# A change to a kernel

A Trainium2 kernel in raw Bass. Each change is traced through the code before it is run; then its result is given, and at the end why.

## The inputs

The reference program's inputs, by name, type and shape:

~~~text
x: float32 [1, 1024, 128]
ctx_768: float32 [1, 6404, 96]
L0_xattn_Wq: float32 [128, 128]
L0_xattn_bq: float32 [128]
L0_xattn_Wk: float32 [96, 128]
L0_xattn_bk: float32 [128]
L0_xattn_Wv: float32 [96, 128]
L0_xattn_bv: float32 [128]
L0_ffn_Wg: float32 [8, 128]
L0_ffn_ln_scale: float32 [8, 128]
L0_ffn_ln_bias: float32 [8, 128]
L0_ffn_W1: float32 [8, 128, 32]
L0_ffn_b1: float32 [8, 32]
L0_ffn_W2: float32 [8, 32, 128]
L0_ffn_b2: float32 [8, 128]
L1_xattn_Wq: float32 [128, 512]
L1_xattn_Wk: float32 [96, 512]
L1_xattn_Wv: float32 [96, 512]
L1_xattn_Wo: float32 [512, 128]
L1_xattn_bo: float32 [128]
L1_ffn_gw: float32 [128, 32]
L1_ffn_gb: float32 [32]
L1_ffn_w1: float32 [32, 128, 64]
L1_ffn_b1: float32 [32, 64]
L1_ffn_w3: float32 [32, 128, 64]
L1_ffn_b3: float32 [32, 64]
L1_ffn_w2: float32 [32, 64, 128]
L1_ffn_b2: float32 [32, 128]
L1_ffn_sw1: float32 [128, 128]
L1_ffn_sb1: float32 [128]
L1_ffn_sw3: float32 [128, 128]
L1_ffn_sb3: float32 [128]
L1_ffn_sw2: float32 [128, 128]
L1_ffn_sb2: float32 [128]
~~~

## The kernel

This version passes the check below. Parts that the changes do not touch are left out, as marked.

~~~python
from contextlib import ExitStack
import concourse.bass as bass
from concourse import mybir
F32 = mybir.dt.float32
F32R = mybir.dt.float32r
BF16 = mybir.dt.bfloat16
U32 = mybir.dt.uint32
ALU = mybir.AluOpType
ACT = mybir.ActivationFunctionType
AX = mybir.AxisListType.X
P = 128
TOK = 1024
# ... lines 13 to 16 left out
CD = 96
KT = 126
TILES = 51
# ... lines 20 to 25 left out
HEADS = 8
HD = 64
# ... lines 28 to 47 left out
FIRST_PAIRS, FIRST_KP = ((0, 1), (2, 3), (6, 7)), 4
GT = 4
GROUPS_H = -(-TILES // GT)
STEPS = TT // 2
TWO_STEPS = GROUPS_H // 2 * STEPS
FIRST_STEPS = TWO_STEPS + STEPS
KEYS_AT = (3, 6, 8, 10, 13, 15, 18, 20, 22, 24)
QUERIES_FIRST = (16, 21)
LOWEST = -3.0e38
EARLY = (3, 3, 5)
# ... lines 58 to 66 left out
RING = 16
AHEAD = RING - 1
PROBS = 2 * GT
LAST_ROWS = KEYS - (TILES - 1) * KT
def group_tiles(c):
    return min(GT, TILES - c * GT)
def rows_of(t):
    return LAST_ROWS if t == TILES - 1 else KT
def block_tiles(b):
    return range(b * GT, b * GT + group_tiles(b))
def projected_in(h, b):
    group = GROUPS_H * h + b + AHEAD
    return group if group < GROUPS_H * HEADS else None
def group_parts(g):
    n = group_tiles(g % GROUPS_H)
# ... lines 82 to 90 left out
def key_bank(g):
    return FIRST_KP + g % 2 if g < EARLY[0] else FIRST_KP
def steps_in(h, b):
    group = GROUPS_H * h + b + AHEAD - 1
    if group >= GROUPS_H * HEADS:
        return [], [], []
    steps = [group * STEPS + i for i in range(STEPS)]
    middle = [GROUPS_H * STEPS + b] if h == 0 and b < STEPS else []
# ... lines 99 to 103 left out
def by_vector(h, t):
    return h == HEADS - 1 or t % GT == GT - 1
def vector_done(h, t):
    before = h * (TILES // GT)
    return before + (max(t, 1) if h == HEADS - 1 else (t + 1) // GT)
def vector_adds(h, t):
    before = h * (TILES // GT)
    return before + (max(t, 1) if h == HEADS - 1 else t // GT + 1)
def build_program(nc, x, ctx_rows, ctx_t, a_wq, a_bq, a_wkt, a_bk, a_wv, a_bv,
# ... lines 113 to 116 left out
    with ExitStack() as ctx:
# ... lines 118 to 126 left out
        ps = ctx.enter_context(nc.psum_tensor("ps", [P, 8, HALF], F32))
# ... lines 128 to 154 left out
        wv1_f = v_mem[0:CD, 2 * TOK:2 * TOK + HEADS * HD]
# ... lines 156 to 159 left out
        in_x, in_a, in_wv, in_f0, in_c, in_f1 = (sem(f"in_{n}") for n in ("x", "a", "wv", "f0", "c", "f1"))
# ... lines 161 to 169 left out
        a_q, a_qsb, a_qhi, a_qlo, a_rows, a_chi, a_clo, a_wvs, a_qcopy, a_acczero, a_o, a_out, a_rsum, a_x = (
# ... lines 171 to 178 left out
        ring_rows = sem("ring_rows")
        c_qproj, c_qhi, c_qlo, c_qlow, c_kp, c_khi, c_kfull = (
            sem(f"c_{n}") for n in ("qproj", "qhi", "qlo", "qlow", "kp", "khi", "kfull"))
        a_ones = sem("a_ones")
        c_klo_first, c_klo = sem("c_klo_first"), sem("c_klo")
# ... lines 184 to 210 left out
        pmax, pmin, qmax, qmin, keep = (over_ctx(TT, GROUPS) for _ in range(5))
        x3_t = over_ctx(TOK)
        with ExitStack() as first:
# ... lines 214 to 223 left out
            wv1_hi = sb_a("wv1_hi", [P, HEADS * HD], F32R)
# ... lines 225 to 254 left out
        rows_hi, rows_lo = (w[0:KT, 0:CH * P].rearrange("p (j c) -> p j c", j=CH)[:, :, 0:CD + 1] for w in (wv1_hi, wv1_lo))
        with ExitStack() as second:
            def sb_b(name, shape, dt=F32):
                return second.enter_context(nc.sbuf_tensor(name, shape, dt))
            ring = sb_b("ring", [P, RING, GT, 2, KT], F32R)
# ... lines 260 to 263 left out
            chunk_max = sb_b("chunk_max", [P, 2, TT, GROUPS_H])
# ... lines 265 to 289 left out
        def f32(ap):
            return ap.bitcast(F32)
# ... lines 292 to 295 left out
        def context_lo(eng, first, end, done):
            part = slice(first, end)
            eng.wait_ge(a_chi, (end - 1) // CHUNKS + 1)
            eng.tensor_tensor(keys_hl[0:CD, part, 1, :], ctx_f.rearrange("p (n k) -> p n k", k=KT)[:, part, :],
                              f32(keys_hl[0:CD, part, 0, :]), ALU.subtract).then_inc(done, 1)
# ... lines 301 to 305 left out
        def _(sp):
# ... lines 307 to 311 left out
            for q in range(CH):
                part = slice(q * CHUNKS * KT, (q + 1) * CHUNKS * KT)
                sp.dma_start(ctx_f[:, part], ctx_t[:, part]).then_inc(in_ctx[q], 16)
                if q == 0:
                    sp.dma_start(wv1_f, c_wv_in).then_inc(in_wv, 16)
# ... lines 317 to 345 left out
            def next_weights(h):
                sp.wait_ge(c_qproj, 2 * (h - 1))
                sp.dma_start(wq1[:, h % 2, :], c_wq_in[h]).then_inc(c_wq[h % 2], 16)
                sp.wait_ge(c_kp, GROUPS_H * (h - 1))
# ... lines 350 to 383 left out
        def _(pool):
# ... lines 385 to 401 left out
            pool.wait_ge(ln_out, TT)
            context_lo(pool, 0, CLO_FIRST, a_clo)
            pool.wait_ge(a_wvs, 1)
            pool.wait_ge(a_clo, 1)
            pool.tensor_tensor(wv1_lo[0:CD, :], wv1_f, f32(wv1_hi[0:CD, :]), ALU.subtract).then_inc(a_wvs, 1)
            pool.wait_ge(a_wvs, 2)
            context_lo(pool, CLO_FIRST, CHUNKS, a_clo)
            for q in range(1, CH):
                pool.wait_ge(a_clo, q + 1)
                context_lo(pool, q * CHUNKS, (q + 1) * CHUNKS, a_clo)
            pool.wait_ge(a_clo, CH + 1)
            pool.wait_ge(a_qhi, 2)
            pool.tensor_copy(q_shift[0:CD, :], f32(q_max[0:CD, :])).then_inc(a_qcopy, 1)
            pool.wait_ge(a_qcopy, 1)
            pool.tensor_copy(q_pad[0:CD, :], f32(q_max[0:CD, :])).then_inc(a_qcopy, 1)
            pool.wait_ge(a_qcopy, 2)
            pool.wait_ge(a_qlo, 1)
            pool.tensor_tensor(q_all[0:CD, :], q_raw, f32(q_max[0:CD, :]), ALU.subtract).then_inc(a_qlo, 1)
            pool.memset(f32(keys_hl[CD:P, :, 1, :]), 0.0).then_inc(a_rows, 1)
            pool.wait_ge(a_rows, 6)
            pool.memset(f32(keys_hl[CD:CD + 1, TILES - 1, 1, PAD_AT:KT]), 1.0).then_inc(a_rows, 1)
            pool.wait_ge(a_qlo, 2)
            with pool.Fori(0, CHUNKS) as g:
                k1 = pool.snap(g + 1)
                for j in range(CH):
                    pool.wait_ge(a_rhi[j], k1)
                    pool.wait_ge(a_lo[(j - 1) % CH], k1 if j else g)
                    pool.tensor_tensor(rows_lo[:, j, :], vslot[:, j, 0:CD + 1], f32(rows_hi[:, j, :]),
                                       ALU.subtract).then_inc(a_lo[j], 1)
            pool.wait_ge(attended[CH - 1], CHUNKS)
            pool.memset(f32(q_low[0:HD, :, :]), 0.0).then_inc(ring_rows, 1)
# ... lines 433 to 439 stand in the diff
                    pool.tensor_tensor(x_tok[:, :, :], x_tok[:, :, :], bo1[:, :].unsqueeze(1).to_broadcast([P, TT, D]),
                                       ALU.add).then_inc(c_bo, 1)
                    pool.wait_ge(c_bo, 1)
                if g == AHEAD - 1:
                    pool.memset(f32(ring[0:HD, g:RING, :, 1, :]), 0.0).then_inc(ring_rows, 1)
                    pool.wait_ge(ring_rows, 2 * g + 2)
                    pool.memset(f32(ring[0:TT, g:RING, :, 1, :]), 1.0).then_inc(ring_rows, 1)
                else:
# ... lines 448 to 453 stand in the diff
                    pool.wait_ge(ln_out, 2 * TT)
                pool.tensor_tensor(ring[HD:P, g, 0:n, 1, :], k_full[:, g % 2, 0:n, :], f32(ring[HD:P, g, 0:n, 0, :]),
                                   ALU.subtract).then_inc(c_klo_first, 1)
            def normalize(h):
                pool.wait_ge(c_turn, 80 * h + 80)
                pool.wait_ge(c_acc, h + 1)
                pool.tensor_tensor(acc[:, h % BATCH, :], acc[:, h % BATCH, :], spread_sums[:, h % 2, :],
                                  ALU.mult).then_inc(c_rden, 1)
            def queries_lo(h, half):
                raw = spread_sums[half * HD:(half + 1) * HD, (h + 1) % 2, :]
                pool.wait_ge(c_kept, queries_kept(h))
                if half == 0:
                    pool.wait_ge(c_qhi, 2 * h + 2)
                    hi = q_heads[0:HD, h % 3, cols(half)]
                else:
                    pool.wait_ge(c_qlow, h + 1)
                    hi = q_low[HD:P, h % 3, cols(half)]
                pool.tensor_tensor(q_heads[HD:P, h % 3, cols(half)], raw, f32(hi), ALU.subtract).then_inc(c_qlo, 1)
            for h in range(HEADS):
                sums = psums[:, h % 2, :]
                for t in range(1, TILES):
                    if t == 4 * GT + 2 and h:
                        pool.wait_ge(c_sum, adds_to(h, t - 1))
                        normalize(h - 1)
                        pool.wait_ge(c_rden, 2 * h)
                    if t in (8 * GT, 10 * GT) and h + 2 < HEADS:
                        half = (t // GT - 8) // 2
                        pool.wait_ge(c_sum, adds_to(h, t - 1))
                        queries_lo(h + 2, half)
                        pool.wait_ge(c_qlo, 2 * (h + 2) + half + 1)
                    n, r = TILES * h + t, rows_of(t)
                    width = HALF if by_vector(h, t) else TOK
                    pool.wait_ge(c_exped, 2 * n + 2)
                    if t == 1:
                        if h >= 2:
                            pool.wait_ge(c_sums, h - 1)
                        if h == 0:
                            pool.wait_ge(c_klo_first, AHEAD)
# ... lines 492 to 498 left out
                    pool.wait_ge(c_sum, adds_to(h, TILES - 1))
                    pool.wait_ge(c_sumd, vector_done(h, TILES - 1))
                    pool.tensor_tensor(sums[:, HALF:TOK], sums[:, HALF:TOK], psums_v[:, h % 2, :], ALU.add).then_inc(c_sum, 1)
            pool.wait_ge(c_attended, TILES * HEADS)
            pool.wait_ge(c_sum, adds_to(HEADS - 1, TILES - 1))
            pool.memset(f32(spread1[2 * E1:3 * E1, :, :]), 0.0).then_inc(g_b2, 1)
            pool.wait_ge(g_b2, 2)
            pool.tensor_tensor(b2_parts[2 * E1:3 * E1, :], b2_1[:, :], f32(b2_parts[0:E1, :]), ALU.subtract).then_inc(g_b2, 1)
            pool.wait_ge(g_b2, 3)
            for m in range(PAIRS1):
                pool.wait_ge(g_whi, m + 1)
                pool.tensor_tensor(w_parts[:, m % W_SLOTS, 1, :], pair_w[:, m, 0:2 * P], f32(w_parts[:, m % W_SLOTS, 0, :]),
                                   ALU.subtract).then_inc(g_wlo, 1)
        @block.scalar
        def _(act):
            def std_of(n, twice=False):
                act.wait_ge(ln_var, n + 1)
                if twice:
                    act.activation(std[:, :], mean_var[:, :, 1], ACT.Sqrt, bias=eps2_col[:, :],
                                   scale=1.0 + EPS).then_inc(ln_std, 1)
                else:
                    act.activation(std[:, :], mean_var[:, :, 1], ACT.Sqrt, bias=eps_col[:, :]).then_inc(ln_std, 1)
            def turned(n, dst):
                act.wait_ge(tr_psum, 2 * n + 1)
                act.copy(dst[:, 0:HALF], ps[:, 6, :]).then_inc(tr_act, 1)
            act.wait_ge(consts, 4)
            act.activation(first_std[:, :], zero_col[:, :], ACT.Sqrt, bias=eps_col[:, :])
            std_of(0)
            turned(0, xn_t)
            def context_hi(q):
                part = slice(q * CHUNKS, (q + 1) * CHUNKS)
                act.wait_ge(in_ctx[q], 16)
# ... lines 531 to 541 stand in the diff
                act.wait_ge(a_vproj[j], g + 1)
                if g:
                    act.wait_ge(a_vout[j], 16 * g)
                act.copy(v_stage[:, j, :], ps[0:KT, 4 + j, :]).then_inc(a_vevac[j], 1)
                if n in (1, 5):
                    context_hi(n // 4 + 1)
            act.activation(first_std[:, :], zero_col[:, :], ACT.Exp)
            def exp0(jj, kv, kp):
                act.wait_ge(a_padd[jj], kp)
                act.wait_ge(a_plo0[jj], kp)
                for half in range(2):
                    u = 2 * jj + half
                    act.wait_ge(scored[u], kv)
                    act.activation(probs0[:, jj, cols(half)], ps[0:KT, u, :], ACT.Exp, scale=float(D) ** -0.5)
            def exp0_hi(jj, kv, kp):
                for half in range(2):
                    u = 2 * jj + half
                    act.wait_ge((a_av0, attended)[half][(jj - 1) % CH], kv if jj else kp)
                    act.activation(p_hi[:, cols(half)], ps[0:KT, u, :], ACT.Exp,
                                   scale=float(D) ** -0.5).then_inc(exped[u], 1)
            def exp_tiles(k, k1, k2):
                exp0(1, k1, k)
                exp0_hi(0, k1, k)
                exp0(2, k1, k)
                exp0_hi(1, k1, k)
                if k2 is not None:
                    exp0(0, k2, k1)
                exp0_hi(2, k1, k)
            exp0(0, 1, 0)
            with act.Fori(0, CHUNKS - 1) as g:
                exp_tiles(g, act.snap(g + 1), act.snap(g + 2))
# ... lines 573 to 583 stand in the diff
                         ps[HD:P, key_bank(g), 0:n * KT].rearrange("p (n k) -> p n k", k=KT)).then_inc(c_kfull, 1)
            act.wait_ge(in_f0, 16 * 9)
            act.copy(spread0_r[:, :, :], spread0[:, :, :]).then_inc(f_w, 1)
            for j in range(CH):
                act.wait_ge(a_vout[j], 16 * CHUNKS)
            k_first(0)
            std_of(1, twice=True)
            for g in range(1, EARLY[0]):
                k_first(g)
            turned(1, xn_t)
            for g in range(EARLY[0], EARLY[1]):
                k_first(g)
            act.wait_ge(f_biassb, 1)
            for n in range(2 * G0):
                g, half = n // 2, n % 2
                if n == 2:
                    act.wait_ge(f_pe, PE_MASK)
                    for part in range(2):
                        ins = act.copy(mask_r[:, cols(part)], ps[0:E0, B_MASK[part], :])
                    ins.then_inc(f_masktsb, 1)
                act.wait_ge(f_pe, PE_HIDDEN[n])
                act.activation(hid0[:, g, cols(half)], ps[:, B_HIDDEN[n], :], ACT.Gelu, bias=hb0[:, g:g + 1]).then_inc(f_gelu, 1)
            for g in range(EARLY[1], EARLY[2] - 1):
                k_first(g)
            std_of(2)
            k_first(EARLY[2] - 1)
            turned(2, xn_t)
            def q_hi(h, half, bank):
                act.wait_ge(c_qproj, 2 * h + half + 1)
                act.copy(q_heads[:, h % 3, cols(half)], ps[:, bank, :]).then_inc(c_qhi, 1)
            def q_rows(h):
                act.wait_ge(c_qhi, 2 * h + 2)
                act.copy(q_low[HD:P, h % 3, :], f32(q_heads[0:HD, h % 3, :])).then_inc(c_qlow, 1)
            def k_hi_parts(g, bank):
                act.wait_ge(c_kp, g + 1)
                for part, tiles in group_parts(g):
                    for half in range(2):
                        ins = act.copy(ring[half * HD:(half + 1) * HD, g % RING, tiles, 0, :],
                                       ps[part * HD:(part + 1) * HD, bank, 0:(tiles.stop - tiles.start) * KT]
                                       .rearrange("p (n k) -> p n k", k=KT))
                ins.then_inc(c_khi, 1)
            def acc_out(h):
                act.wait_ge(c_attended, TILES * (h + 1))
                if h >= BATCH:
                    act.wait_ge(c_out, 1)
                act.copy(acc[:, h % BATCH, :], ps[:, B_ACC, :]).then_inc(c_acc, 1)
            def sums_out(h):
                act.wait_ge(c_sums, h + 1)
                act.copy(spread_sums[:, h % 2, :], ps[:, B_SUMS[h], :]).then_inc(c_kept, 1)
            def queries_out(h):
                act.wait_ge(c_qproj, 2 * h + 2)
                if h >= 3:
                    act.wait_ge(c_rden, 2 * (h - 2))
                act.copy(spread_sums[:, (h + 1) % 2, :], ps[:, B_QUERIES, :]).then_inc(c_kept, 1)
            def queries_hi(h, low):
                act.wait_ge(c_kept, queries_kept(h))
                for half in range(2):
                    dst = q_low[HD:P, h % 3, cols(half)] if low else q_heads[0:HD, h % 3, cols(half)]
                    ins = act.copy(dst, spread_sums[half * HD:(half + 1) * HD, (h + 1) % 2, :])
                    if not low:
                        ins.then_inc(c_qhi, 1)
                if low:
                    ins.then_inc(c_qlow, 1)
            for half in range(2):
                q_hi(0, half, FIRST_PAIRS[2][half])
            q_rows(0)
            for n in range(FIRST_STEPS):
                if n < TWO_STEPS:
                    first = FIRST_PAIRS[2 * n % 3][0]
                    act.wait_ge(c_max, 4 * n + 2)
                    if n >= 2:
# ... lines 655 to 661 stand in the diff
            act.activation(first_std[:, :], zero_col[:, :], ACT.Exp)
            def exps(h, t):
                n, r = TILES * h + t, rows_of(t)
                if t % GT == 0:
                    h0, t0 = divmod(n + len(block_tiles(t // GT)) - 1 - PROBS, TILES)
                    if h0 < 0:
                        act.wait_ge(c_klo_first, AHEAD)
                    else:
                        act.wait_ge(c_sum, adds_to(h0, t0))
                        if vector_done(h0, t0):
                            act.wait_ge(c_sumd, vector_done(h0, t0))
                for half in range(2):
                    u = 2 * n + half
                    act.wait_ge(c_scored, u + 1)
                    act.activation(probs[0:r, n % PROBS, cols(half)], ps[0:r, score_bank(t, half), :], ACT.Exp,
                                   scale=float(HD) ** -0.5).then_inc(c_exped, 1)
            for h in range(HEADS):
                for b in range(GROUPS_H):
                    if b == 0 and h:
                        acc_out(h - 1)
                    for t in block_tiles(b):
                        exps(h, t)
                    g = projected_in(h, b)
                    if g is not None:
                        k_hi_parts(g, B_KEYS)
                    if b == 1 and h:
                        sums_out(h - 1)
                    if b == QUERIES_AT and h + 2 < HEADS:
                        queries_out(h + 2)
                    if b in (QUERIES_AT + 1, QUERIES_AT + 2) and h + 2 < HEADS:
                        queries_hi(h + 2, b == QUERIES_AT + 2)
            acc_out(HEADS - 1)
            def w_hi(m):
# ... lines 695 to 697 left out
                act.copy(w_parts[:, m % W_SLOTS, 0, :], pair_w[:, m, 0:2 * P]).then_inc(g_whi, 1)
            act.wait_ge(in_f1, 16 * 5)
            act.copy(spread1[0:2 * E1, :, :], spread_raw[0:2 * E1, :, :])
            for part in range(2):
                ins = act.copy(b2_parts[part * E1:(part + 1) * E1, :], b2_1[:, :])
# ... lines 703 to 708 left out
            act.copy(x_hi[:, 0:HALF], ps[:, B_TURN, :]).then_inc(g_xhi, 1)
            act.wait_ge(tr_psum, 8)
            act.copy(xn_t[:, HALF:TOK], ps[:, B_TURN + 1, :]).then_inc(tr_act, 1)
            act.copy(x_hi[:, HALF:TOK], ps[:, B_TURN + 1, :]).then_inc(g_xhi, 1)
# ... lines 713 to 723 left out
            def gates_out(half):
                for part in (0, 2):
                    act.copy(cw_parts[part * E1:(part + 1) * E1, cols(half)],
                             ps[0:E1, B_CHOICE + half, :]).then_inc(g_cwtsb, 1)
            for k in range(ITEMS):
                silu_of(k)
                if k < AHEAD_UP:
                    act.copy(gate_way[:, k, :], ps[:, UP_BANKS[up_set(k)][1], :]).then_inc(g_out, 1)
# ... lines 732 to 738 left out
        def _(dve):
            def layernorm(n, src, dst):
# ... lines 741 to 753 left out
                for t in range(TT):
                    dve.tensor_scalar(dst[:, t, :], src[:, t, :], mean_var[:, t, 0:1], rstd[:, t:t + 1],
                                      ALU.subtract, ALU.mult).then_inc(ln_out, 1)
# ... lines 757 to 791 left out
            def probs_lo(j, k1):
                for half in range(2):
                    dve.wait_ge(exped[2 * j + half], k1)
                    dve.tensor_tensor(p_lo[:, cols(half)], probs0[:, j, cols(half)], f32(p_hi[:, cols(half)]),
                                      ALU.subtract).then_inc((a_plo0, a_padd)[half][j], 1)
# ... lines 797 to 863 left out
            def q_lo(h, half, bank):
                dve.wait_ge(c_qhi, 2 * h + half + 1)
                q = q_heads[HD:P, h % 3, cols(half)]
                dve.tensor_tensor(q, ps[HD:P, bank, :], f32(q), ALU.subtract).then_inc(c_qlo, 1)
            def k_lo(g, bank):
                dve.wait_ge(c_khi, g + 1)
                for part, tiles in group_parts(g):
                    rows = slice(part * HD, (part + 1) * HD)
                    ins = dve.tensor_tensor(ring[HD:P, g % RING, tiles, 1, :],
                                            ps[rows, bank, 0:(tiles.stop - tiles.start) * KT]
                                            .rearrange("p (n k) -> p n k", k=KT),
                                            f32(ring[rows, g % RING, tiles, 0, :]), ALU.subtract)
                ins.then_inc(c_klo, 1)
            def maxima(step, count, banks):
                g, i = step // STEPS, 2 * (step % STEPS)
                h, c = divmod(g, GROUPS_H)
                dve.wait_ge(c_max, 2 * count + 2)
                dve.tensor_reduce(chunk_max[:, h % 2, i:i + 2, c], ps[:, banks[0]:banks[1] + 1, 0:group_tiles(c) * KT], AX,
                                  ALU.max).then_inc(c_reduced, 1)
            def row_maxima(h, count):
                dve.wait_ge(c_reduced, count)
                groups = chunk_max[:, h % 2, :, :] if h else chunk_max[:, 0, :, 0:GROUPS_H:2]
# ... lines 886 to 907 left out
                for half in range(2):
                    tiles = slice(half * (TT // 2), (half + 1) * (TT // 2))
                    ins = dve.tensor_tensor(x_tok[:, tiles, :],
                                            ps[:, PAIRS[1][half], :].rearrange("p (t d) -> p t d", d=D),
                                            x_tok[:, tiles, :], ALU.add)
                ins.then_inc(c_x, 1)
            def add_last_output():
                dve.wait_ge(c_rden, 2 * HEADS - 1)
                for t in range(TT):
                    u, half = divmod(t, 2)
                    t = half * (TT // 2) + u
                    dve.wait_ge(c_out, 3 + u // 2)
                    ins = dve.scalar_tensor_tensor(out=x_tok[:, t, :], in0=ps[:, LAST_OUT[u // 2][half], tile_cols(u)],
                                                   scalar=rden[:, t:t + 1], in1=x_tok[:, t, :], op0=ALU.mult, op1=ALU.add)
                ins.then_inc(c_x, 1)
            def first_maxima(n):
                dve.wait_ge(c_max, 4 * n + 4 if n < TWO_STEPS else 2 * (n + TWO_STEPS) + 2)
                c, i = 2 * (n // STEPS), 2 * (n % STEPS)
                if n >= TWO_STEPS:
                    first = FIRST_PAIRS[(n + TWO_STEPS) % 3][0]
                    dve.tensor_reduce(chunk_max[:, 0, i:i + 2, c], ps[:, first:first + 2, 0:group_tiles(c) * KT], AX,
                                      ALU.max).then_inc(c_reduced, 1)
                else:
                    dve.wait_ge(c_over, n + 1)
                    for half in range(2):
                        extra = beyond[:, n % 2, half, :]
                        dve.tensor_tensor_reduce(out=extra, in0=ps[:, FIRST_PAIRS[(2 * n + 1) % 3][half], 0:GT * KT], in1=extra,
                                                 scale=1.0, scalar=LOWEST, op0=ALU.add, op1=ALU.max,
                                                 accum_out=chunk_max[:, 0, i + half, c:c + 1]).then_inc(c_reduced, 1)
            for half in range(2):
                dve.wait_ge(c_qhi, half + 1)
# ... lines 939 to 946 stand in the diff
            shift(0, B_AUX)
            def add_rows(h, t):
                n, r = TILES * h + t, rows_of(t)
                first = 1 if h == HEADS - 1 else GT - 1
                sums, new = psums_v[:, h % 2, :], probs[0:KT, n % PROBS, HALF:TOK]
                dve.wait_ge(c_exped, 2 * n + 2)
                if t > first:
                    dve.wait_ge(c_sumd, vector_adds(h, t) - 1)
                    dve.tensor_tensor(sums[0:r, :], sums[0:r, :], new[0:r, :], ALU.add).then_inc(c_sumd, 1)
                    return
                if h >= 2:
                    dve.wait_ge(c_sums, h - 1)
                if h < HEADS - 1:
                    dve.tensor_copy(sums, new).then_inc(c_sumd, 1)
                else:
                    dve.tensor_tensor(sums, probs[0:KT, (n - 1) % PROBS, HALF:TOK], new, ALU.add).then_inc(c_sumd, 1)
            count = GROUPS_H * STEPS
            for h in range(HEADS):
                for b in range(GROUPS_H):
                    before, middle, behind = steps_in(h, b)
                    for k, step in enumerate(before):
                        maxima(step, count + k, PAIRS[k])
                    if h == HEADS - 1:
                        for t in block_tiles(b)[:2]:
                            if t:
                                add_rows(h, t)
                    if (h, b) == (BATCH, BATCH_AT):
                        add_outputs(0)
                    if b == GROUPS_H - 1 and h + 1 < HEADS:
                        shift(h + 1, B_SHIFT)
                    count += len(before)
# ... lines 978 to 987 left out
                    if b == GROUPS_H - 2 and h + 1 < HEADS:
# ... lines 989 to 1003 left out
            for half in range(2):
                dve.wait_ge(g_xhi, half + 1)
                dve.tensor_tensor(x_lo[:, cols(half)], ps[:, B_TURN_V + half, :], f32(x_hi[:, cols(half)]),
                                  ALU.subtract).then_inc(g_xlo, 1)
# ... lines 1008 to 1019 left out
            dve.tensor_tensor(gp, gl, over(gm, TT, E1), ALU.subtract).then_inc(g_exp, 1)
# ... lines 1021 to 1044 left out
            link(dve.tensor_tensor(gp.rearrange("p t (g m) -> p t g m", m=E1 // GROUPS), members,
                                   over(keep, TT, GROUPS, E1 // GROUPS), ALU.subtract))
# ... lines 1047 to 1069 left out
            for half in range(2):
                dve.wait_ge(g_cwtsb, 2 * half + 2)
                dve.tensor_tensor(cw_parts[E1:2 * E1, cols(half)], ps[0:E1, B_CHOICE + half, :],
                                  f32(cw_parts[0:E1, cols(half)]), ALU.subtract).then_inc(g_spread_ready, 1)
            for k in range(2, 4):
                joined(k)
            for j in range(ITEMS - 2):
                weighted(j)
                if j + 4 < AHEAD_UP:
                    joined(j + 4)
                if j + AHEAD_UP < ITEMS:
                    joined(j + AHEAD_UP)
            for half in range(2):
                dve.wait_ge(g_y, ITEMS - 1 + half)
                dve.tensor_scalar(x3_t[:, cols(half)], ps[:, B_Y + half, :], sb2[:, :], None, ALU.add).then_inc(g_fin[half], 1)
        @block.tensor
        def _(pe):
            def turn(n, src, layernorm=None):
                for t in range(TT):
                    if layernorm is not None:
                        pe.wait_ge(ln_out, layernorm * TT + t + 1)
                    ins = pe.transpose(ps[:, 6 + t // 4, tile_cols(t % 4)], src[:, t, :], ident[:, :])
                    if t % 4 == 3:
                        ins.then_inc(tr_psum, 1)
            def idle(n, bank, width=P):
                for _ in range(n):
                    pe.matmul(ps[:, bank, 0:width], ident[:, :], ident[:, 0:width], start=True, stop=True)
            def turn_idling(n, src, layernorm, bank):
                for t in range(TT):
                    pe.wait_ge(ln_out, layernorm * TT + t + 1)
                    ins = pe.transpose(ps[:, 6 + t // 4, tile_cols(t % 4)], src[:, t, :], ident[:, :])
                    if t % 4 == 3:
                        ins.then_inc(tr_psum, 1)
                    if t < TT - 1:
                        idle(1, bank, HD)
            def turned(n):
# ... lines 1106 to 1112 stand in the diff
            pe.wait_ge(in_a, 16 * 6)
            for half in range(2):
                pe.wait_ge((tr_act, tr_dve)[half], 1)
                pe.matmul(ps[:, 3 + half, :], wq0[:, :], xn_t[:, cols(half)], start=True, stop=True).then_inc(a_q, 1)
            for half in range(2):
                pe.wait_ge(a_qsb, half + 1)
                pe.matmul(ps[0:CD + 1, 6 + half, :], wkt0[:, :], q0_t[:, cols(half)], start=True, stop=True).then_inc(a_q, 1)
            def values0(n):
                g, j = divmod(n, CH)
                if n == 0:
                    pe.wait_ge(a_wvs, 2)
                if n in (0, CLO_FIRST, CHUNKS, 2 * CHUNKS):
                    pe.wait_ge(a_clo, (0, CLO_FIRST, CHUNKS, 2 * CHUNKS).index(n) + 1)
                if n == CH - 1:
                    pe.wait_ge(a_qlo, 1)
                if g:
                    pe.wait_ge(a_vevac[j], g)
                v = ps[0:KT, 4 + j, :]
                pe.matmul(v, keys_hl[0:CD, n, 0, :], wv1_hi[0:CD, :], start=True, stop=False)
                pe.matmul(v, keys_hl[0:CD, n, 0, :], wv1_lo[0:CD, :], start=False, stop=False)
                pe.matmul(v, keys_hl[0:CD, n, 1, :], wv1_hi[0:CD, :], start=False, stop=True).then_inc(a_vproj[j], 1)
            pe.wait_ge(a_ones, 2)
            pe.wait_ge(a_rows, 1)
            for g in range(CHUNKS):
                for i in range(TT):
                    if g == 0 and i % (TT // 2) == 0:
                        pe.wait_ge(a_qhi, 2 * i // TT + 1)
                    if i == 0:
                        pe.wait_ge(a_chi, (g * CH + CH - 1) // CHUNKS + 1)
                    pair = (TT * g + i) // 2
                    if i % 2 == 0 and pair >= 2:
# ... lines 1144 to 1149 stand in the diff
                values0(n)
            pe.wait_ge(c_found, 1)
            pe.wait_ge(a_vevac[0], CHUNKS)
            for t in range(TT):
                ins = pe.matmul(ps[CD:CD + 1, B_MAX + t // 4, tile_cols(t % 4)], row_max[:, t:t + 1], neg_ident[:, :],
                                start=True, stop=True)
            ins.then_inc(c_row, 1)
            values0(TILES - 1)
            def scores0(jj, kv, kp, first=False):
                pe.wait_ge(slot_keys[jj], kv)
                for half in range(2):
                    u = 2 * jj + half
                    if first:
                        pe.wait_ge(shifted, half + 1)
                    pe.wait_ge(exped[u], kp)
                    s = ps[0:KT, u, :]
                    pe.matmul(s, kslot[0:CD + 1, jj, 0, :], q_shift[0:CD + 1, cols(half)], start=True, stop=False)
                    pe.matmul(s, kslot[0:CD, jj, 0, :], q_all[0:CD, cols(half)], start=False, stop=False)
                    pe.matmul(s, kslot[0:CD + 1, jj, 1, :], q_pad[0:CD + 1, cols(half)], start=False,
                              stop=True).then_inc(scored[u], 1)
            def attend0(j, k1):
                pe.wait_ge(a_lo[j], k1)
                for half in range(2):
                    o = ps[0:CD + 1, 6 + half, :]
                    pe.wait_ge((a_plo0, a_padd)[half][j], k1)
                    pe.matmul(o, rows_hi[:, j, :], p_hi[:, cols(half)], start=False, stop=False, skip_group_check=True)
                    pe.matmul(o, rows_lo[:, j, :], p_hi[:, cols(half)], start=False, stop=False, skip_group_check=True)
                    pe.matmul(o, rows_hi[:, j, :], p_lo[:, cols(half)], start=False, stop=False,
                              skip_group_check=True).then_inc((a_av0, attended)[half][j], 1)
            pe.wait_ge(a_qlo, 2)
            def chunk0(k, k1, k2):
                scores0(2, k1, k)
                attend0(0, k1)
                if k2 is not None:
                    scores0(0, k2, k1)
                attend0(1, k1)
                if k2 is not None:
                    scores0(1, k2, k1)
                attend0(2, k1)
            scores0(0, 1, 0, first=True)
            scores0(1, 1, 0)
            pe.wait_ge(a_vevac[CH - 1], CHUNKS)
            pe.wait_ge(a_acczero, 1)
            with pe.Fori(0, CHUNKS - 1) as g:
                chunk0(g, pe.snap(g + 1), pe.snap(g + 2))
            chunk0(CHUNKS - 1, CHUNKS, None)
            pe.wait_ge(a_o, 2)
            for t in range(TT):
                ins = pe.matmul(ps[:, t % 4, (t // 4) * 256:(t // 4) * 256 + D + 1], o0[:, tile_cols(t)], wv0[:, :],
                                start=True, stop=True)
            ins.then_inc(a_out, 1)
            def k_proj(g):
                h, c = divmod(g, GROUPS_H)
                if c == 0:
# ... lines 1204 to 1210 stand in the diff
                at, width = c * GT * KT, group_tiles(c) * KT
                pe.matmul(ps[:, key_bank(g), 0:width], wk1[:, h % 2, :], ctx_f[:, at:at + width], start=True,
                          stop=True).then_inc(c_kp, 1)
            pe.wait_ge(f_w, 3)
            pe.wait_ge(consts, 1)
            for g in range(G0):
                ins = pe.matmul(ps[:, B_AUX, g:g + 1], w1b[:, tile_cols(g)], ones[:, 0:1], start=True, stop=True)
            ins.then_inc(f_pe, 1)
            for g in range(EARLY[0]):
                k_proj(g)
            pe.wait_ge(a_x, 1)
            idle(5, B_HIDDEN[2])
            turn_idling(1, xn, 1, B_HIDDEN[2])
            idle(3, B_HIDDEN[2])
            turned(1)
            pe.wait_ge(in_f0, 16 * 9)
            for t in range(TT):
                ins = pe.matmul(ps[:, B_LOGITS, t * E0:(t + 1) * E0], xn_t[:, tile_cols(t)], wgt, start=True, stop=True)
            ins.then_inc(f_pe, 1)
            def hidden(n):
                g, half = n // 2, n % 2
                pe.matmul(ps[:, B_HIDDEN[n], :], w1s[:, tile_cols(g)], xn_t[:, cols(half)], start=True, stop=True).then_inc(f_pe, 1)
            for n in range(2):
                hidden(n)
            for g in range(EARLY[0], EARLY[1]):
                k_proj(g)
            pe.wait_ge(f_step, 5)
            for t in range(TT):
                ins = pe.transpose(ps[0:E0, B_MASK[t // 4], tile_cols(t % 4)], mask0[:, t, :], ident[:, :])
            ins.then_inc(f_pe, 1)
            for n in range(2, 2 * G0):
# ... lines 1242 to 1259 left out
            for g in range(EARLY[1], EARLY[2]):
                k_proj(g)
            idle(4, B_HIDDEN[2])
            turn_idling(2, xn, 2, B_HIDDEN[2])
            idle(3, B_HIDDEN[2])
# ... lines 1265 to 1275 left out
            def k_proj_parts(g, bank):
                h, c = divmod(g, GROUPS_H)
# ... lines 1278 to 1284 left out
            def max_scores(step, banks):
                g, i = step // STEPS, 2 * (step % STEPS)
                h, c = divmod(g, GROUPS_H)
                pe.wait_ge(c_khi, g + 1)
                pe.wait_ge(c_qhi, 2 * h + 2)
                pe.wait_ge(c_qlow, h + 1)
                for half, q in enumerate((q_heads, q_low)):
                    rows = slice(half * HD, (half + 1) * HD)
                    pe.matmul(ps[:, banks[half], 0:group_tiles(c) * KT], q[rows, h % 3, tile_cols(i + half)],
                              ring[rows, g % RING, 0:group_tiles(c), 0, :], start=True, stop=True).then_inc(c_max, 1)
# ... lines 1295 to 1297 left out
            def scores1(h, t, half, reduced):
                n, r = TILES * h + t, rows_of(t)
                g, j = GROUPS_H * h + t // GT, t % GT
                if j == 0 and half == 0:
                    pe.wait_ge(c_khi, g + 1)
                    if g < AHEAD:
                        pe.wait_ge(c_klo_first, g + 1)
                    else:
                        pe.wait_ge(c_klo, g - AHEAD + 1)
# ... lines 1307 to 1315 left out
                elif n >= GT:
# ... lines 1317 to 1323 left out
                if j == 1 and half == 0 and g >= 1:
                    pe.wait_ge(c_klo, min(g, GROUPS_H * HEADS - AHEAD))
                s = ps[0:r, k % BANKS_S, :]
                pe.matmul(s, ring[:, g % RING, j, 0, 0:r], q_heads[:, h % 3, cols(half)], start=True, stop=False)
                pe.matmul(s, ring[:, g % RING, j, 1, 0:r], q_low[:, h % 3, cols(half)], start=False,
# ... lines 1329 to 1371 left out
            pe.wait_ge(ring_rows, 1)
            pe.wait_ge(c_qhi, 2)
            pe.wait_ge(c_qlow, 1)
            def first_products(c, i, banks, q_rows, start, stop):
                pe.wait_ge(c_khi, c + 1)
                for half, q in enumerate(q_rows):
                    rows = slice(half * HD, (half + 1) * HD)
                    ins = pe.matmul(ps[:, banks[half], 0:group_tiles(c) * KT], q[rows, tile_cols(i + half)],
                                    ring[rows, c % RING, 0:group_tiles(c), 0, :], start=start, stop=stop)
                    if stop:
                        ins.then_inc(c_max, 1)
            first_q = q_heads[:, 0, :], q_low[:, 0, :]
            for n in range(FIRST_STEPS):
                c, i = 2 * (n // STEPS), 2 * (n % STEPS)
                if n < TWO_STEPS:
                    banks = FIRST_PAIRS[2 * n % 3]
                    if n == 1:
                        pe.wait_ge(c_qlo, 2)
                    if n >= 2:
                        pe.wait_ge(c_reduced, 2 * n - 2)
                    first_products(c, i, banks, first_q, True, False)
                    if n < 2 * STEPS:
                        pe.wait_ge(c_neg, 1 + i // STEPS)
                    first_products(c + 1, i, banks, (q_neg, q_neg), False, True)
                    if n:
                        pe.wait_ge(c_over, n)
                    first_products(c + 1, i, FIRST_PAIRS[(2 * n + 1) % 3], first_q, True, True)
                else:
                    if n == TWO_STEPS + 1:
                        pe.wait_ge(c_over, TWO_STEPS)
                    else:
                        pe.wait_ge(c_reduced, 2 * TWO_STEPS + {0: -2, 2: 0, 3: 1}[n - TWO_STEPS])
                    first_products(c, i, FIRST_PAIRS[(n + TWO_STEPS) % 3], first_q, True, True)
                if n in KEYS_AT:
                    k_proj(EARLY[2] + KEYS_AT.index(n))
                if n in QUERIES_FIRST:
                    half = QUERIES_FIRST.index(n)
# ... lines 1409 to 1418 stand in the diff
                    before, middle, behind = steps_in(h, b)
                    for k, step in enumerate(before):
                        pe.wait_ge(c_reduced, count + k - 1)
                        if k and h == 0 and b == 0:
                            pe.wait_ge(c_shift, 2)
                        max_scores(step, PAIRS[k])
                    reduced = count + len(before)
                    count = reduced
                    for t in block_tiles(b):
                        for half in range(2):
                            scores1(h, t, half, reduced - len(before) // 2)
                            if b == GROUPS_H - 1 and t % GT == 2 and half == 0 and h + 1 < HEADS:
                                pe.wait_ge(c_exped, 2 * (TILES * h + b * GT) + B_SHIFT + 1)
                                row_shift(h + 1, B_SHIFT)
                        if t % GT == 2:
                            if before:
                                pe.wait_ge(c_reduced, reduced)
                            for step in middle:
                                max_scores(step, PAIRS[1])
                                count += 1
                            if (h, b) == (BATCH, BATCH_AT):
                                pe.wait_ge(c_rden, 2 * BATCH)
                                for done in range(BATCH):
                                    ins = project_out(done, PAIRS[1], done == 0, done == BATCH - 1)
                                ins.then_inc(c_out, 1)
                    for k, step in enumerate(behind):
                        if k == 0:
                            pe.wait_ge(c_exped, 2 * (TILES * h + b * GT) + BANKS_S)
                        elif middle:
                            pe.wait_ge(c_reduced, count)
                        elif (h, b) == (BATCH, BATCH_AT):
# ... lines 1450 to 1472 left out
            def warm(n, bank, width=2 * D):
                for _ in range(n):
# ... lines 1475 to 1620 left out
~~~

## The check

Each version is built for the chip and then run in the instruction-level simulator with its race detector on. The run must end, and the outputs must be finite and agree with the reference within bounds. A version can fail by a data race, a semaphore race, a deadlock, NaN or inf, wrong values, a read of memory that it has not written, or a refusal by the build. The simulator fills memory that was never written with NaN and refuses most reads of bytes that still belong to an earlier tile.

## Change 1, to the kernel above

~~~diff
--- before.py
+++ after.py
@@ -433,7 +433,9 @@
             for g in range(AHEAD):
                 n = group_tiles(g % GROUPS_H)
                 if g:
-                    pool.wait_ge(c_klo_first, g)
+                    pool.wait_ge(ring_rows, 2 * g + 1)
+                    if g <= EARLY[-1]:
+                        pool.wait_ge(c_klo_first, g)
                 if g == EARLY[-1]:
                     pool.wait_ge(ln_out, 3 * TT)
                     pool.wait_ge(in_c, 48)
@@ -448,6 +450,8 @@
                     pool.memset(f32(ring[0:HD, g, :, 1, :]), 0.0).then_inc(ring_rows, 1)
                     pool.wait_ge(ring_rows, 2 * g + 2)
                     pool.memset(f32(ring[0:TT, g, :, 1, :]), 1.0).then_inc(ring_rows, 1)
+                if g >= EARLY[-1]:
+                    continue
                 pool.wait_ge(ring_rows, 2 * g + 3)
                 pool.wait_ge(c_kfull, g + 1)
                 if g == 1:
@@ -531,11 +535,11 @@
                 act.copy(keys_hl[0:CD, part, 0, :],
                          ctx_f.rearrange("p (n k) -> p n k", k=KT)[:, part, :]).then_inc(a_chi, 1)
             context_hi(0)
+            act.wait_ge(in_wv, 16)
+            act.copy(wv1_hi[0:CD, :], wv1_f).then_inc(a_wvs, 1)
             for half in range(2):
                 act.wait_ge(a_q, 3 + half)
                 act.copy(q_max[0:CD + 1, cols(half)], ps[0:CD + 1, 6 + half, :]).then_inc(a_qhi, 1)
-            act.wait_ge(in_wv, 16)
-            act.copy(wv1_hi[0:CD, :], wv1_f).then_inc(a_wvs, 1)
             act.copy(halves(q_raw), ps[0:CD, 6:8, :]).then_inc(a_qlo, 1)
             for n in range(TILES):
                 g, j = divmod(n, CH)
@@ -573,11 +577,13 @@
             exp_tiles(CHUNKS - 1, CHUNKS, None)
             act.wait_ge(attended[CH - 1], CHUNKS)
             act.copy(o0[:, 0:HALF], ps[0:CD + 1, 6, :]).then_inc(a_o, 1)
-            def k_first(g):
+            def k_first(g, by_vector=False):
                 n = group_tiles(g % GROUPS_H)
                 act.wait_ge(c_kp, g + 1)
                 act.copy(ring[:, g, 0:n, 0, :],
                          ps[:, key_bank(g), 0:n * KT].rearrange("p (n k) -> p n k", k=KT)).then_inc(c_khi, 1)
+                if by_vector:
+                    return
                 if g >= 2:
                     act.wait_ge(c_klo_first, g - 1)
                 act.copy(k_full[:, g % 2, 0:n, :],
@@ -655,7 +661,7 @@
                         act.wait_ge(c_reduced, 2 * n - 2)
                     act.activation(beyond[:, n % 2], ps[:, first:first + 2, 0:GT * KT], ACT.Relu).then_inc(c_over, 1)
                 if n in KEYS_AT:
-                    k_first(EARLY[2] + KEYS_AT.index(n))
+                    k_first(EARLY[2] + KEYS_AT.index(n), by_vector=True)
                 if n in QUERIES_FIRST:
                     q_hi(1, QUERIES_FIRST.index(n), B_AUX)
             q_rows(1)
@@ -939,8 +945,17 @@
                 dve.tensor_scalar(q_neg[:, cols(half)], ps[:, FIRST_PAIRS[2][half], :], -1.0, None, ALU.mult).then_inc(c_neg, 1)
             for half in range(2):
                 q_lo(0, half, FIRST_PAIRS[2][half])
+            def k_lo_early(g):
+                n = group_tiles(g % GROUPS_H)
+                dve.wait_ge(c_khi, g + 1)
+                if g == EARLY[-1]:
+                    dve.wait_ge(ring_rows, 2 * g + 2)
+                dve.tensor_tensor(ring[HD:P, g, 0:n, 1, :], ps[HD:P, key_bank(g), 0:n * KT].rearrange("p (n k) -> p n k", k=KT),
+                                  f32(ring[HD:P, g, 0:n, 0, :]), ALU.subtract).then_inc(c_klo_first, 1)
             for n in range(FIRST_STEPS):
                 first_maxima(n)
+                if n in KEYS_AT:
+                    k_lo_early(EARLY[2] + KEYS_AT.index(n))
                 if n in QUERIES_FIRST:
                     q_lo(1, QUERIES_FIRST.index(n), B_AUX)
             row_maxima(0, GROUPS_H * STEPS)
@@ -1106,7 +1121,7 @@
                 pe.wait_ge(tr_act, n + 1)
                 pe.wait_ge(tr_dve, n + 1)
             pe.wait_ge(consts, 1)
-            for _ in range(30):
+            for _ in range(19):
                 pe.matmul(ps[:, 5, 0:P], ones[:, :], ones[:, :], start=True, stop=True)
             pe.wait_ge(in_id, 16)
             turn_idling(0, xn, 0, 5)
@@ -1144,6 +1159,8 @@
                         pe.wait_ge(max_reduced, pair - 1)
                     pe.matmul(ps[:, i % 4, 0:CK], q_max[0:CD + 1, tile_cols(i)],
                               keys_hl[0:CD + 1, g * CH:g * CH + CH, 0, :], start=True, stop=True).then_inc(max_scored, 1)
+                    if g == 0 and i in (1, 3, 5):
+                        idle(3, 5)
                     if g and i in (1, 3, 5):
                         values0((g - 1) * CH + i // 2)
             for n in (TILES - 3, TILES - 2):
@@ -1204,7 +1221,9 @@
                     pe.wait_ge(c_wk[h % 2], 16 * (h // 2 + 1))
                 if g == 1:
                     pe.wait_ge(f_biassb, 1)
-                if g >= 1 and key_bank(g) == key_bank(g - 1):
+                if g > EARLY[-1]:
+                    pe.wait_ge(c_klo_first, g)
+                elif g >= 1 and key_bank(g) == key_bank(g - 1):
                     pe.wait_ge(c_kfull, g)
                 elif g >= 2:
                     pe.wait_ge(c_kfull, g - 1)
@@ -1409,10 +1428,12 @@
                     if half:
                         pe.wait_ge(c_qlo, 3)
                     q_proj(1, half, B_AUX)
+            pe.wait_ge(c_klo_first, AHEAD)
+            idle(8, FIRST_KP)
             pe.wait_ge(c_qlo, 4)
             pe.wait_ge(ring_rows, 2 * AHEAD + 1)
             row_shift(0, B_AUX)
-            pe.wait_ge(c_kfull, AHEAD)
+            idle(3, FIRST_KP)
             count = GROUPS_H * STEPS
             for h in range(HEADS):
                 for b in range(GROUPS_H):
~~~

### Trace

1. The diff in order.
   - Pool loop: for g≥1 it waits `ring_rows` 2g+1; `c_klo_first` g only for g≤5; the subtraction is skipped for g≥5.
   - ACT: the `wv1_hi` copy (`in_wv`, `a_wvs`) moves ahead of the `q_max` copies.
   - ACT `k_first`: `by_vector` skips the `k_full` copy and `c_kfull` for g=5..14.
   - DVE: new `k_lo_early(g)` reads PSUM bank 4 and ring hi, writes ring lo rows 64..127 and increments `c_klo_first`.
   - PE: 30 warm-up matmuls become 19; `idle(3, 5)` is added at chunk group 0; `k_proj` for g>5 waits `c_klo_first` g; the tail wait `c_kfull` 15 becomes `c_klo_first` 15, with idles into bank 4.

2. Constants. `EARLY[-1]` is 5, `AHEAD` 15. `KEYS_AT` has ten entries, so ACT, DVE and PE all handle g=5..14 at n=3,6,8,10,13,15,18,20,22,24. The last pairing is g=14 at n=24. GROUPS_H is 13. The factor `80 * h` does not help fix TT, but `group_tiles` and the bank index `6 + t // 4` over TT slots fit TT=8, so STEPS=4, TWO_STEPS=24 and FIRST_STEPS=28. Entry n=24 is inside the loop.

3. Pool `ring_rows`. The `q_low` memset gives 1. Trip g gives 2g+2 and 2g+3. At g=1 the wait is 3, reached by trip 0. At g=5 it is 11, the end of trip 4. At g=14 it is 29, and the two memsets bring 31, which equals PE's `2 * AHEAD + 1`. The ones-memset over the zeros still waits `2 * g + 2`. No ordering inside Pool depends on a removed wait.

4. Do the run-ahead memsets of slots 6..15 hit bytes still used? They touch only `ring[0:HD, g, :, 1, :]` (`g:RING` at g=14), while DVE writes `ring[HD:P, ...]` and ACT writes index 0. They now follow `c_klo_first` 5 and `ln_out` 3*TT rather than `c_klo_first` g. First-phase attention memory was already released by `attended[CH - 1]`. Could `beyond` lie under slots 14 and 15? In the old code, the 14:16 memset could run after ACT's n=22 while ACT still wrote `beyond` at n=23, so that overlay would have raced already. Allocation lines 260 to 289 are left out; no printed line shows an overlay.

5. Two engines now increment `c_klo_first`: Pool to 5, DVE from 6. Can DVE's first increment arrive among Pool's five? `k_lo_early(5)` waits `ring_rows` 12, the first memset of Pool trip 5, which Pool issues only after `pool.wait_ge(c_klo_first, g)` with g=5. So increments 1..5 have landed and been observed. ACT's last small wait, `c_klo_first` 3 in `k_first(4)`, precedes `k_first(5)` in ACT's queue, which the Trainium skill's PSUM page calls strict FIFO, and DVE waits `c_khi` 6 from that. PE waits 6..14 and later values, each met by one DVE increment. No wait can be met by alternative increments.

6. Bank 4 reuse. `key_bank(g)` is 4 for g≥3. `k_proj(5)` is not above 5, so it takes the `elif` with wait `c_kfull` 5, which ACT's g=0..4 supply. `k_proj(6)` waits `c_klo_first` 6, the end of `k_lo_early(5)`, and that waited `c_khi` 6, so both readers have finished. For g=14 the wait is 14, from DVE at n=22. ACT's read and DVE's read of the bank are separated by `dve.wait_ge(c_khi, g + 1)`. That matters because the Trainium skill's PSUM page says even two reads by different engines on one bank and quadrant collide.

7. Deadlock by hand.
   - n=3: PE issues both products, then `k_proj(5)`. ACT does Relu, then `k_first(5)` on `c_kp` 6. DVE's `first_maxima(3)` needs `c_max` 16 and `c_over` 4, both issued before those, then needs `c_khi` 6 and `ring_rows` 12.
   - Pool at trip 5 needs `ln_out` 3*TT, which is DVE work done before PE could transpose for turn 2, and `in_c` 48, as before. It needs nothing from DVE's loop.
   - n=6: PE `k_proj(6)` wants DVE's n=3 result; DVE has no dependence on n=6 for that.
   - n=21: `c_qlo` 3 comes from DVE n=16.
   - n=24: PE wants `c_klo_first` 14 from n=22; ACT gives `c_khi` 15; DVE finishes g=14 with `c_klo_first` 15.
   - Keys for c=12 at n=24 need `c_khi` 13, from `k_first(12)` at n=20.
   No cycle.

8. The DVE operand: in0 is PSUM, in1 SBUF, so one PSUM input; all start at partition 64; output to SBUF as F32R, as the Pool instruction had it. For g=12, n is 3, width 378, and PE wrote 378 columns. The difference is the same one formerly taken through `k_full`. The values agree.

9. Remaining users of the old counts. Pool waits `c_kfull` up to 5 only. PE's `c_kfull` 15 is gone; `c_klo_first` 15 is stronger, since it covers hi and lo reads. Pool's `h == 0` and ACT's `exps` still wait `c_klo_first` 15, now reached by 5 + 10. Lines 1278 to 1284 are left out and could hold another wait; nothing printed says so.

10. Tail idles. `idle(8, FIRST_KP)` writes bank 4 after `c_klo_first` 15, so no reader remains. Does B_AUX equal 4? At n=16 `q_proj(1, 0, B_AUX)` would then have shared the bank with the key stream without a wait; moreover `if g == 1: pe.wait_ge(f_biassb, 1)` guards `key_bank(1)`, bank 5, after B_AUX was filled. B_AUX is 5 by inference, so the idles miss it. Later bank 4 writers are on PE.

11. `idle(3, 5)` at g=0, i=1,3,5. The q0 products occupy banks 3 and 4, the wkt0 products 6 and 7, scores 0..3. Bank 5 is first filled with data by `values0(1)` at g=1, i=3, which opens with `start=True`. `ident` was waited through `in_id`. Nobody reads bank 5 earlier. Dropping warm-up matmuls moves no semaphore.

12. The moved `wv1_hi` copy waits `in_wv`, a DMA that SP issues right after the q=0 context DMA; `context_hi(0)` already waits that one's `in_ctx[0]`. No ACT result is needed for it in the printed lines. `a_wvs` stays ACT 1, Pool 2. `rows_hi`, a view of the same bytes, is written in the later loop.

13. Weighing. The riskiest new access is DVE's read of bank 4 and its increments on a semaphore formerly Pool's; `dve.wait_ge(ring_rows, 2 * g + 2)` and PE's `pe.wait_ge(c_klo_first, g)` close both. Residual risk is the left-out allocation and `k_proj_parts` lines. The forecast is that the version passes.

Verdict before the run: it passes the check (chance of passing: 86 in 100).

### Result

The version passed the check. It also gave the right result on a Trainium2 chip.

## Why change 1 passed

A near version failed with a semaphore race:

~~~text
SemaphoreRace: DVE (I-5139) increments semaphore 192:c_klo_first from 5 to 6 and is not ordered after Pool (I-369)'s wait for it >= 4, which can be met by Pool (I-367) (incremented it to 4) and also by this update: on hardware the wait may pass after either.
~~~

From that version to this one:

~~~diff
--- before.py
+++ after.py
@@ -434,6 +434,7 @@
                 n = group_tiles(g % GROUPS_H)
                 if g:
-                    pool.wait_ge(c_klo_first, min(g, EARLY[-1]))
                     pool.wait_ge(ring_rows, 2 * g + 1)
+                    if g <= EARLY[-1]:
+                        pool.wait_ge(c_klo_first, g)
                 if g == EARLY[-1]:
                     pool.wait_ge(ln_out, 3 * TT)
@@ -948,4 +949,6 @@
                 n = group_tiles(g % GROUPS_H)
                 dve.wait_ge(c_khi, g + 1)
+                if g == EARLY[-1]:
+                    dve.wait_ge(ring_rows, 2 * g + 2)
                 dve.tensor_tensor(ring[HD:P, g, 0:n, 1, :], ps[HD:P, key_bank(g), 0:n * KT].rearrange("p (n k) -> p n k", k=KT),
                                   f32(ring[HD:P, g, 0:n, 0, :]), ALU.subtract).then_inc(c_klo_first, 1)
@@ -1426,8 +1429,10 @@
                         pe.wait_ge(c_qlo, 3)
                     q_proj(1, half, B_AUX)
+            pe.wait_ge(c_klo_first, AHEAD)
+            idle(8, FIRST_KP)
             pe.wait_ge(c_qlo, 4)
             pe.wait_ge(ring_rows, 2 * AHEAD + 1)
             row_shift(0, B_AUX)
-            pe.wait_ge(c_klo_first, AHEAD)
+            idle(3, FIRST_KP)
             count = GROUPS_H * STEPS
             for h in range(HEADS):
~~~

The place most likely to break is `c_klo_first` passing from Pool to DVE. Pool makes increments 1 to 5 (g=0..4), DVE makes 6 to 15 (g=5..14), and Pool itself waits on the values 1 to 5.

In the near version `k_lo_early(5)` waited only for `c_khi` 6. ACT reaches that after its own `c_klo_first` wait of 3 in `k_first(4)`, so nothing placed DVE's increment after Pool's wait for 4 or 5, or after the increments which those waits count. The message says this of the wait for 4: DVE's update from 5 to 6 is not ordered after Pool (I-369)'s wait for it >= 4.

This version adds `dve.wait_ge(ring_rows, 2 * g + 2)`, which is 12 at g=5. Pool's first memset of trip 5 supplies 12, behind `pool.wait_ge(c_klo_first, g)` with g=5, so all of Pool's waits up to 5 come first. The near version's `min(g, EARLY[-1])` also repeated a wait for 5 in trips 6 to 14, beside DVE's updates; `if g <= EARLY[-1]:` removes those. The message does not name them, and Pool has already seen 5 in trip 5 when it reaches them.

The rule behind the message: an increment that could meet another engine's wait in place of the one meant for it must be ordered after that wait or after the increments that the wait counts. The near version on a chip: not run.

The trace in hindsight. The forecast was right. Step 5 decided it: it asked whether DVE's first increment could fall among Pool's five and closed that with `ring_rows` 12 behind Pool's wait for 5. The near version's message confirms that this was the live risk. Step 13 lists the DVE wait among the closing lines but leaves out `if g <= EARLY[-1]:`, which also differs from the near version; step 1 had recorded it. Step 5 leaves out PE's waits in `scores1` for values from 1 up; they come after PE's own wait for 15, so no increment is still to come. Step 4 rests on left-out allocation lines, step 9 leaves `k_proj_parts` open, and step 10 infers that `B_AUX` is 5; the pass shows no fault from them in the simulator, and the chip run gave the right result.

To carry over. When a semaphore's increments move from one engine to another partway through its count, check that the new engine's first increment is ordered, for every smaller wait on that semaphore that it could help to meet, after the wait or after the increments that the wait counts.
